# A change to a kernel

A Trainium2 kernel in raw Bass. Each change is traced through the code before it is run; then its result is given, and at the end why.

## The inputs

From the reference program:

~~~python
kernel_name = 'mk_decoder_postln_d1_seqx_r4_331bc4'
~~~

The reference program's inputs, by name, type and shape:

~~~text
x: float32 [16, 112, 1024]
ctx_4096: float32 [16, 375, 1024]
L0_attn_Wqkv: float32 [1024, 768]
L0_attn_bqkv: float32 [768]
L0_attn_Wo: float32 [256, 1024]
L0_attn_bo: float32 [1024]
L0_xattn_Wq: float32 [1024, 1024]
L0_xattn_bq: float32 [1024]
L0_xattn_Wk: float32 [1024, 1024]
L0_xattn_bk: float32 [1024]
L0_ffn_gate_qweight: int32 [128, 2752]
L0_ffn_gate_scales: float32 [8, 2752]
L0_ffn_gate_qzeros: int32 [8, 344]
L0_ffn_gate_g_idx: int32 [1024]
L0_ffn_up_qweight: int32 [128, 2752]
L0_ffn_up_scales: float32 [8, 2752]
L0_ffn_up_qzeros: int32 [8, 344]
L0_ffn_up_g_idx: int32 [1024]
L0_ffn_down_qweight: int32 [344, 1024]
L0_ffn_down_scales: float32 [21, 1024]
L0_ffn_down_qzeros: int32 [21, 128]
L0_ffn_down_g_idx: int32 [2752]
~~~

## The kernel

This version passes the check below. Parts that the changes do not touch are left out, as marked.

~~~python
from contextlib import ExitStack
import numpy as np
import concourse.bass as bass
from concourse import mybir
F32 = mybir.dt.float32
F16 = mybir.dt.float16
BF16 = mybir.dt.bfloat16
I32 = mybir.dt.int32
U32 = mybir.dt.uint32
ALU = mybir.AluOpType
ACT = mybir.ActivationFunctionType
AX = mybir.AxisListType
RMAX = bass.bass_isa.ReduceOp.max
P = 128
EPS = 1e-5
PASSES = ((0, 0), (0, 1), (1, 0))
def decoder_layer(nc, t_in, out):
    x_d, ctx_d = t_in["x"], t_in["ctx_4096"]
    NB, S, D = x_d.shape
    CTX = ctx_d.shape[1]
# ... lines 21 to 24 left out
    KC = D // P
    HC = HD // P
    GB = 4
    NG = NB // GB
    TG = GB * S
    NT = NB * S
    NI = -(-FF // P)
    FP = NI * P
# ... lines 33 to 35 left out
    CP = [min(P, CTX - c * P) for c in range(-(-CTX // P))]
    CC = len(CP)
    XS = 1024.0
# ... lines 39 to 48 left out
    with ExitStack() as ctx:
        def sem(name):
            return ctx.enter_context(nc.semaphore(name))
# ... lines 52 to 55 left out
        def carve(byte, shape, dt):
            size = {F32: 4, I32: 4, U32: 4, F16: 2, BF16: 2}[dt]
            n = int(np.prod(shape)) * size
            assert byte % 4 == 0 and n % 4 == 0 and byte + n <= ARENA, (byte, n)
            v = arena[:, byte // 4:(byte + n) // 4]
            if dt is not F32:
                v = v.bitcast(dt)
            if len(shape) == 2:
                v = v.rearrange("p (a b) -> p a b", b=shape[1])
            elif len(shape) == 3:
                v = v.rearrange("p (a b c) -> p a b c", b=shape[1], c=shape[2])
            elif len(shape) == 4:
                v = v.rearrange("p (a b c d) -> p a b c d", b=shape[1], c=shape[2], d=shape[3])
            return v
        at_x2t = 0
        at_tab = at_x2t + KC * NT * 4
        at_rest = at_tab + 4 * 2 * D + 2 * FP + 2 * 2 * D
# ... lines 73 to 77 left out
        at_ctx = at_m + KC * D * 4
        at_ctxt = at_ctx + 3 * CC * D * 4
        at_pt3 = at_ctxt + KC * CTX * 4
        at_ub = at_pt3 + CC * S * 4
# ... lines 82 to 84 left out
        sel = [carve(at_tab + m * 4 * P, [2, P], BF16) for m in range(2)]
        tabc = [carve(at_tab + 8 * P + s * 8 * P, [2, 2 * P], BF16) for s in range(2)]
        selc = carve(at_tab + 24 * P, [P], BF16)
# ... lines 88 to 99 stand in the diff
        acc_u = carve(at_ctxt, [D], F32)
        part = carve(at_ctxt + 4 * D, [D], F32)
# ... lines 102 to 112 left out
        xs = carve(at_ctx, [GB, D], F32)
        v_sb = carve(at_ctx + GB * D * 4, [GB, HD], F32)
        bo_b = carve(at_ctx + (GB + 1) * D * 4, [D], F32)
        vb_b = carve(at_ctx + (GB + 2) * D * 4, [HD], F32)
        xr = carve(at_ctxt, [2, D], F32)
# ... lines 118 to 126 stand in the diff
        at_tmp = at_ctx + (GB + 2) * D * 4 + HD * 4
        idx_b = carve(at_tmp, [2, D], BF16)
        idx_w = carve(at_tmp + 4 * D, [FF], BF16)
        assert at_tmp + 4 * D + 2 * FF <= at_ctxt
# ... lines 131 to 170 left out
        ident = sb("ident", [P, P], F32)
        ones = sb("ones", [P, 1], F32)
        ident_h = sb("ident_f16", [P, P], F16)
        sp_ = sb("logits", [P, CTX + 1], F32)
        small = sb("small", [P, 192], F32)
        used = [0]
        def col(name, n=1):
            used[0] += n
            return small[:, used[0] - n:used[0]]
        bqk = col("bqk", 2 * HC)
        mx1, nm1, rs1, rc1 = col("mx1", GB), col("nm1", GB), col("rs1", GB), col("rc1", GB)
        st, mv, ve, rstd, mhalf = col("st", 12), col("mv", 2), col("ve"), col("rstd"), col("mhalf")
        bqc, bkc, v2, v2s, c0 = col("bqc", KC), col("bkc", KC), col("v2", KC), col("v2s", KC), col("c0")
        rr, nm3, rs3, rc3 = col("rr", GB), col("nm3"), col("rs3", GB), col("rc3", GB)
        amx, amr, pw, fac = col("amx", 3), col("amr", 3), col("pw", 4), col("fac", 3)
        inv_g, sc_u, inv_d, ghu = col("inv_g"), col("sc_u"), col("inv_d"), col("ghu")
        rowid, nib, four = col("rowid", 1), col("nib", 1), col("masks", KC)
        row8, row21, rq, rsg, rex, rfac = [col(a, n) for a, n in (
            ("row_mod_groups", 1), ("row_mod_down_groups", 1), ("row_int", 3), ("row_sign", 2), ("row_exponent", 2),
# ... lines 190 to 195 stand in the diff
        xmx, xmr, pwx, fx, abv, pwb, fo, ko, kq = [col(a) for a in ("xmx", "xmr", "pwx", "fx", "abv", "pwb", "fo", "ko", "kq")]
# ... lines 197 to 202 stand in the diff
        CT_ACT, CT_DVE = (0, 1, 2, 3, 4, 6), (5, 7)
        NA, ND = len(CT_ACT), len(CT_DVE)
        LOW = 1e-25
# ... lines 206 to 212 left out
        s_xt = sem("xT_in_psum"); s_xh = sem("xT_hi_ready"); s_xl = sem("xT_lo_ready")
# ... lines 214 to 216 left out
        s_xm = sem("x_max_ready"); s_xr1 = sem("x_max_all"); s_xf1 = sem("x_factor_step")
        s_gf = sem("group_factor_step"); s_ko = sem("output_factor")
# ... lines 219 to 226 stand in the diff
        s_ml = sem("m_lo_ready"); s_gl = sem("g_lo_ready"); s_ih = sem("f16_identity"); s_seen2 = sem("wait_seen")
        s_ube = sem("u_rows_copied")
# ... lines 229 to 241 left out
        s_cx = [sem(f"ctx_chunk{c}_in") for c in range(CC)]
        s_ct = sem("ctxT_in_psum"); s_cta = sem("ctxT_even_copied"); s_ctd = sem("ctxT_odd_copied")
        s_g = sem("g_in_psum"); s_ge = sem("g_copied"); s_re = sem("row_term_ready")
# ... lines 245 to 262 left out
        def rows(ap, n):
            return ap[bass.ds(n * S, S), :]
        x_rows = x_d.rearrange("b s d -> (b s) d")
        NLN = 2 * NB
        NGATHER = 3 * NI - 1
        def down_no(i):
            if isinstance(i, int) and i >= NI - 2:
                return NGATHER - NI + i
            return 3 * i + 4
# ... lines 272 to 278 stand in the diff
            for b in range(GB):
                n = g * GB + b
                yield b, n, (lambda k, b=b: has or b + k < GB)
        def wd_parts(i):
            if isinstance(i, int):
                return [wd[:, i, l, :] for l in range(2)]
            return [wd[:, bass.ds(i, 1), l, :].rearrange("p o c -> p (o c)") for l in range(2)]
        T = {}
        @block.vector
        def _(dve):
# ... lines 289 to 316 left out
            def x_max(g):
                for b in range(GB):
                    dve.wait_ge(s_xs[b], 16 * g + 16)
                dve.tensor_reduce(xmx[0:S, :], xs[0:S, :, :].rearrange("p b d -> p (b d)"), AX.X, ALU.max,
                                  apply_absolute_value=True).then_inc(s_xm, 1)
            def x_factor(g):
                k = [0]
                def step(ins):
                    ins.then_inc(s_xf1, 1)
                    k[0] += 1
                    dve.wait_ge(s_xf1, 4 * g + k[0])
# ... lines 328 to 332 left out
            def group_factors(g):
                k = [0]
                def step(ins):
                    ins.then_inc(s_gf, 1)
                    k[0] += 1
                    dve.wait_ge(s_gf, 5 * g + k[0])
# ... lines 339 to 343 left out
            def self_attention(g, more, beside=()):
# ... lines 345 to 358 left out
                dve.reciprocal(rc1[0:S, :], rs1[0:S, :]).then_inc(s_rc, 1)
# ... lines 360 to 394 left out
            def step(ins):
                ins.then_inc(s_t, 1)
                steps[0] += 1
                dve.wait_ge(s_t, steps[0])
            def table_rows():
                dve.wait_ge(s_tin[0], 144)
                for m in range(3):
                    step(dve.tensor_reduce(amx[:, m:m + 1], s_all[:, at_fl[m]:at_fl[m + 1]], AX.X, ALU.max,
                                           apply_absolute_value=True))
# ... lines 404 to 473 left out
            def w_step(ins):
                ins.then_inc(s_wf1, 1)
# ... lines 476 to 483 left out
            def wo_split():
                dve.wait_ge(s_wo, 16)
                dve.tensor_reduce(wmx[:, 2:3], wo.rearrange("p c n -> p (c n)"), AX.X, ALU.max,
                                  apply_absolute_value=True).then_inc(s_wm, 1)
# ... lines 488 to 497 left out
            for h, landed in enumerate((s_w0, s_w1)):
# ... lines 499 to 502 left out
                dve.tensor_reduce(wmx[:, h:h + 1], wqkv[:, h * KC // 2:(h + 1) * KC // 2, :].rearrange("p c f -> p (c f)"),
                                  AX.X, ALU.max, apply_absolute_value=True).then_inc(s_wm, 1)
# ... lines 505 to 532 left out
            def row_term(n, b):
                dve.wait_ge(s_xr3[b % 2], slot_fills(n, b))
                dve.wait_ge(s_yout[b % 2], 16 * NB // 2 + slot_fills(n, b))
                if not known(n, 2):
                    dve.wait_ge(s_x2t, 2 * (n - 1))
                dve.tensor_tensor_reduce(yo[0:S, b % 2, :], xr3[0:S, b % 2, :], u_b[0:S, :], 1.0, 0.0,
                                         ALU.mult, ALU.add, rr[0:S, b:b + 1]).then_inc(s_re, 1)
            def softmax_in(n, b):
                dve.wait_ge(s_re, n + 1)
                dve.tensor_scalar(rr[0:S, b:b + 1], rr[0:S, b:b + 1], c0[0:S, :], D ** -0.5, ALU.add,
# ... lines 543 to 549 stand in the diff
            def context_t(n):
# ... lines 551 to 582 stand in the diff
                for c in range(CC):
                    ins = dve.scalar_tensor_tensor(pt3[0:CP[c], 1, c, :], bk[4][0:CP[c], c * P:c * P + S], XS,
                                                   pt3[0:CP[c], 0, c, :], ALU.mult, ALU.subtract)
                ins.then_inc(s_pl, 1)
            def x2t_lo(n):
                for j in range(2):
                    dve.wait_ge(s_hi, 2 * n + j + 1)
                    dve.scalar_tensor_tensor(x2t[:, 1, 4 * j:4 * j + 4, bass.ds(n * S, S)],
                                             bk[j][:, 0:TG].rearrange("p (a t) -> p a t", a=4), XS,
                                             x2t[:, 0, 4 * j:4 * j + 4, bass.ds(n * S, S)],
                                             ALU.mult, ALU.subtract).then_inc(s_lo, 1)
            def add_attended(n, b):
                y = yo[0:S, b % 2, :]
# ... lines 596 to 602 stand in the diff
                    cols = slice(h * HALF, (h + 1) * HALF)
                    dve.wait_ge(s_at, 2 * n + h + 1)
                    dve.scalar_tensor_tensor(y[:, cols], bk[6 + h][0:S, :], rc3[0:S, b:b + 1],
                                             xr3[0:S, b % 2, cols], ALU.mult, ALU.add).then_inc(s_y3, 1)
            def normalise(n, b):
                y = yo[0:S, b % 2, :]
                norm_stats(y, NB + n, s_y3, 2 * n + 1)
                norm_apply(y, NB + n, s_n)
            def cross_attention(g, more):
                for b, n, has in batches(g, more):
                    softmax_in(n, b)
# ... lines 614 to 624 stand in the diff
                        row_term(n + 1, (b + 1) % GB)
                    if has(2):
                        context_lo(n + 2, (b + 2) % GB, 0)
                        context_lo(n + 2, (b + 2) % GB, 1)
                    if not known(n, 1):
                        x2t_lo(n - 1)
                    if has(2):
                        context_lo(n + 2, (b + 2) % GB, 2)
            k = [0]
            def factor_step(ins):
                ins.then_inc(s_fs, 1)
                k[0] += 1
                dve.wait_ge(s_fs, k[0])
            def largest_of_m(lo, hi, to):
# ... lines 639 to 660 stand in the diff
            dve.tensor_reduce(mag[:, 1:2], v2, AX.X, ALU.max, apply_absolute_value=True).then_inc(s_mm, 1)
            dve.wait_ge(s_mf, 1)
            factor_step(dve.tensor_scalar(magr[:, 0:1], magr[:, 0:1], LOW, None, ALU.max))
            factor_step(dve.scalar_tensor_tensor(magr[:, 1:2], magr[:, 0:1], 1024.0, magr[:, 1:2], ALU.mult, ALU.add))
            factor_step(dve.tensor_scalar(pwg.bitcast(I32), magr.bitcast(I32), 0x7F800000, None, ALU.bitwise_and))
            factor_step(dve.reciprocal(mag, pwg))
            factor_step(dve.tensor_scalar(fm, mag[:, 0:1], 2.0 ** 14, None, ALU.mult))
            FM = k[0]
            factor_step(dve.tensor_scalar(kg, pwg[:, 0:1], mag[:, 1:2], 1 / XS, ALU.mult, ALU.mult))
# ... lines 670 to 677 stand in the diff
                                         ALU.subtract).then_inc(s_ml, 1)
# ... lines 679 to 684 stand in the diff
            row_term(0, 0)
            cross_attention(0, True)
            with dve.Fori(1, NG - 1) as g:
                cross_attention(g, True)
            cross_attention(NG - 1, False)
            normalise(NB - 1, (NB - 1) % 2)
            def dequant(q, kind, s, e):
                w = wbuf[kind]
                if kind < 2:
# ... lines 694 to 697 left out
                    dve.tensor_tensor(w.bitcast(U32).rearrange("p (j n) -> p j n", j=8),
                                      qw[s][kind].unsqueeze(1).to_broadcast([P, 8, P]),
                                      four.bitcast(U32).unsqueeze(2).to_broadcast([P, 8, P]),
                                      ALU.bitwise_and).then_inc(s_dq, 1)
                else:
                    dve.wait_ge(s_qd, 16 * (e + 1))
                    dve.tensor_scalar(w.bitcast(U32), w.bitcast(U32), nib.bitcast(U32), 15,
                                      ALU.logical_shift_right, ALU.bitwise_and).then_inc(s_dq, 1)
# ... lines 706 to 767 left out
        def _(pool):
            pool.memset(ident[:], 1.0).then_inc(s_cc, 1)
            pool.memset(mhalf, -0.5).then_inc(s_const, 1)
            pool.iota(rowid.bitcast(I32), pattern=[[0, 1]], base=0, channel_multiplier=1).then_inc(s_const, 1)
# ... lines 772 to 776 left out
            pool.tensor_copy(ident_h[:], ident[:]).then_inc(s_ih, 1)
# ... lines 778 to 780 left out
            def x_largest(g):
                pool.wait_ge(s_xm, g + 1)
                pool.sem_inc(s_seen2, 1)
                pool.partition_all_reduce(xmr, xmx, P, RMAX).then_inc(s_xr1, 1)
# ... lines 785 to 798 left out
            pool.partition_all_reduce(wmr[:, 0:2], wmx[:, 0:2], P, RMAX).then_inc(s_wr, 1)
            pool.wait_ge(s_wm, 3)
            pool.partition_all_reduce(wmr[:, 2:3], wmx[:, 2:3], P, RMAX).then_inc(s_wr, 1)
# ... lines 802 to 806 left out
            pool.partition_all_reduce(amr, amx, P, RMAX).then_inc(s_amx, 1)
# ... lines 808 to 818 left out
            def m_chunk(e, i):
                m = 2 * e + i
                pool.wait_ge(s_wq[i], 16 * (e + 1))
                pool.tensor_tensor(part.rearrange("p (c x) -> p c x", c=KC), wq[i],
                                   bkc.unsqueeze(2).to_broadcast([P, KC, P]), ALU.mult).then_inc(s_uc, 1)
                for k, w in enumerate((D // 2, D // 4, D // 8)):
                    pool.wait_ge(s_uc, 4 * m + k + 1)
                    to = part[:, 0:w] if w > P else acc_u[:, bass.ds(m * P, P)]
                    pool.tensor_tensor(to, part[:, 0:w], part[:, w:2 * w], ALU.add).then_inc(s_uc, 1)
                pool.wait_ge(s_uc, 4 * m + 4)
                pool.tensor_tensor(part, wk[:, bass.ds(m, 1), :].rearrange("p o d -> p (o d)"),
                                   bqc[:, bass.ds(m, 1)].to_broadcast([P, D]), ALU.mult).then_inc(s_pu, 1)
# ... lines 831 to 837 left out
            def g_lo(k, y, q):
                t = slice(q * 2 * S, (q + 1) * 2 * S)
                pool.wait_ge(s_ge, k + 1)
                pool.tensor_tensor(gtp[:, 1, y, t], g_f, gtp[:, 0, y, t], ALU.subtract).then_inc(s_gl, 1)
            def cross_attention(g, more):
                for b, n, has in batches(g, more):
                    if not known(n, 1):
                        inverse_std(NB + n - 1, S)
# ... lines 846 to 853 stand in the diff
                g_lo(y, y, 0)
            cross_attention(0, True)
            with pool.Fori(1, NG - 1) as g:
                cross_attention(g, True)
            cross_attention(NG - 1, False)
            inverse_std(2 * NB - 1, S)
# ... lines 860 to 880 left out
        def _(act):
            act.sem_inc(s_me, 2)
            def x_hi(g, places):
                for k in places:
                    act.wait_ge(s_xt, KC * g + k + 1)
                    act.activation(xtp[:, 0, KC - 1 - k, :], bk[xt_bank[k % 4]][:, 0:TG], ACT.Identity, scale=fx).then_inc(s_xh, 1)
            def self_attention(g, more):
# ... lines 888 to 892 left out
                if known(g, 1):
                    act.wait_ge(s_wf1, T["fwo"])
                    for c in range(HC):
                        act.activation(wop[:, c, 0, :], wo[:, c, :], ACT.Identity, scale=fww[:, 1:2]).then_inc(s_woh, 1)
# ... lines 897 to 903 left out
                for c in range(HC):
                    act.wait_ge(s_o, HC * g + c + 1)
                    act.activation(otp[:, 0, c, :], bk[3 - c][:, 0:TG], ACT.Identity, scale=fo).then_inc(s_oh, 1)
# ... lines 907 to 911 left out
            for k in range(KC):
# ... lines 913 to 915 left out
                act.activation(wqp[:, c, 0, :], wqkv[:, c, :], ACT.Identity, scale=fww[:, 0:1]).then_inc(s_wph, 1)
# ... lines 917 to 922 left out
            def m_chunk(e, i, more):
                act.wait_ge(s_m, 2 * e + i + 1)
                if more:
                    act.wait_ge(s_uc, 4 * (2 * e + i) + 1)
                    act.dma_start(wq[i], wq_v[:, :, bass.ds((2 * e + 2 + i) * P, P)]).then_inc(s_wq[i], 16)
                act.activation(m32[:, bass.ds(2 * e + i, 1), :].rearrange("p a b -> p (a b)"),
                               psum[:, i * 1024:(i + 1) * 1024], ACT.Identity).then_inc(s_me, 1)
            def x1t_hi(m, b, bank):
                for j in range(2):
                    act.wait_ge(s_x1t, 2 * m + j + 1)
                    act.activation(xtp[:, 0, 4 * j:4 * j + 4, b * S:(b + 1) * S],
                                   bk[bank + j][:, 0:TG].rearrange("p (a t) -> p a t", a=4),
                                   ACT.Identity, scale=XS).then_inc(s_x1h, 1)
            def g_out(k, y, q):
                act.wait_ge(s_g, k + 1)
                act.activation(gtp[:, 0, y, q * 2 * S:(q + 1) * 2 * S], bk[2 + y % 2][:, 0:2 * S], ACT.Identity,
                               scale=kg, bias=v2s[:, y:y + 1])
                if not known(k, 1):
                    act.wait_ge(s_gl, k)
                act.activation(g_f, bk[2 + y % 2][:, 0:2 * S], ACT.Identity, scale=kg,
                               bias=v2s[:, y:y + 1]).then_inc(s_ge, 1)
            def context_t(n, chunks):
                for c in chunks:
                    act.wait_ge(s_ct, KC * n + c + 1)
# ... lines 947 to 957 stand in the diff
                    act.activation(x2t[:, 0, 4 * j:4 * j + 4, bass.ds(n * S, S)],
                                   bk[j][:, 0:TG].rearrange("p (a t) -> p a t", a=4),
                                   ACT.Identity, scale=XS).then_inc(s_hi, 1)
            def probs_hi(n):
                act.wait_ge(s_pt3, n + 1)
                for c in range(CC):
                    ins = act.activation(pt3[0:CP[c], 0, c, :], bk[4][0:CP[c], c * P:c * P + S], ACT.Identity, scale=XS)
                ins.then_inc(s_ph, 1)
# ... lines 966 to 997 left out
            for i in range(2):
                act.wait_ge(s_yout[i], 16 * (NB // 2 + 1))
# ... lines 1000 to 1013 left out
            for c in reversed(range(KC)):
                if c < KC - 2:
                    act.wait_ge(s_ml, KC - 2 - c)
                act.activation(mp[:, c, 0, :], m32[:, c, :], ACT.Identity, scale=fm).then_inc(s_mh, 1)
# ... lines 1018 to 1038 left out
            def hidden(i, t):
# ... lines 1040 to 1043 left out
                act.activation(g_act[0:n, :], bk[t % 2][0:n, 0:TG], ACT.Silu, scale=inv_g[0:n, :]).then_inc(s_si, 1)
# ... lines 1045 to 1071 left out
        def _(pe):
            def transposed_rows(g, places):
                for k in places:
# ... lines 1075 to 1082 left out
                    mm.then_inc(s_xt, 1)
# ... lines 1084 to 1155 left out
            def x1_transposed(m, b, bank):
                pe.wait_ge(s_xs3[b % 2], 8 * (m - b % 2) + 16)
                for j in range(2):
                    for a in range(4):
                        mm = pe.transpose(bk[bank + j][:, a * S:(a + 1) * S],
                                          xs3[0:S, b % 2, (4 * j + a) * P:(4 * j + a + 1) * P], ident[0:S, 0:S])
                    mm.then_inc(s_x1t, 1)
            def m_chunk(e, i):
                pe.wait_ge(s_wq[i], 16 * (e + 1))
                pe.wait_ge(s_me, 2 * e + i + 1)
                for h in range(2):
# ... lines 1167 to 1182 stand in the diff
                pe.matmul(bk[6][:, y:y + 1], acc_v[:, y * P:(y + 1) * P], ones[:], start=True, stop=True)
            pe.matmul(bk[6][0:S, KC:KC + 1], pc[:, 0:1].to_broadcast([P, S]), ones[:], start=True, stop=True).then_inc(s_v2, 1)
            pe.wait_ge(s_uc, 4 * KC)
            for h in range(2):
                mm = pe.matmul(psum[0:S, 2048 + h * HALF:2048 + (h + 1) * HALF], ones[:].to_broadcast([P, S]),
# ... lines 1188 to 1193 left out
            def context_t(n, b, chunks=range(KC)):
                if chunks[0] == 0:
                    pe.wait_ge(s_cl, CC * (n + 1))
# ... lines 1197 to 1202 stand in the diff
                        pe.wait_ge(s_lo, 2 * (n - 1) - 1)
                    if c in (4, 5, 6, 7):
# ... lines 1205 to 1227 left out
            def attended(n, b):
                pe.wait_ge(s_pl, n + 1)
                for h in range(2):
                    product(bk[6 + h][0:S, :], [(pt3[0:CP[r], w, r, :], cxp[b % 2][0:CP[r], a, r, h * HALF:(h + 1) * HALF])
                                                for r in range(CC) for w, a in PASSES]).then_inc(s_at, 1)
            def x2_transposed(n, b):
                pe.wait_ge(s_n, NB + n + 1)
# ... lines 1235 to 1239 left out
            def cross_attention(g, more):
                for b, n, has in batches(g, more):
                    if known(n, 1):
                        context_t_out(0)
                    else:
                        pe.wait_ge(s_x1l, 2 * (n + GB) if more else 2 * NB)
# ... lines 1246 to 1251 stand in the diff
                    if has(2):
                        pe.wait_ge(s_ge, KC + 4 * n)
                        g_chunk(4 * (b % 2) + 1, 1 - b // 2)
                    if has(1):
                        context_t(n + 1, (b + 1) % GB, range(KC // 2, KC))
                    probs_t(n)
                    if has(2):
                        pe.wait_ge(s_ge, KC + 4 * n + 1)
                        g_chunk(4 * (b % 2) + 2, 1 - b // 2)
# ... lines 1261 to 1266 stand in the diff
                        pe.wait_ge(s_ge, KC + 4 * n + 2)
                        g_chunk(4 * (b % 2) + 3, 1 - b // 2)
                    if not known(n, 1):
                        if not known(n, 2):
# ... lines 1271 to 1275 left out
            for c in reversed(range(KC)):
                pe.wait_ge(s_ml, KC - c)
                for y in range(2):
                    for w, a in PASSES:
                        mm = pe.matmul(bk[2 + y][:, 0:2 * S], mp[:, c, w, y * P:(y + 1) * P], xtp[:, a, c, 0:2 * S],
                                       start=(c == KC - 1 and (w, a) == PASSES[0]),
                                       stop=(c == 0 and (w, a) == PASSES[-1]))
                    if c == 0:
                        mm.then_inc(s_g, 1)
            for y in range(2, KC):
                pe.wait_ge(s_ge, y - 1)
                g_chunk(y, 0)
            pe.wait_ge(s_ube, 1)
            cross_attention(0, True)
            with pe.Fori(1, NG - 1) as g:
                cross_attention(g, True)
            cross_attention(NG - 1, False)
            def free_banks(q):
                if not isinstance(q, int) or q > 0:
                    pe.wait_ge(s_wf, q)
            def gather_strips(q, pieces):
                free_banks(q)
                for j in range(8):
# ... lines 1299 to 1301 left out
                    for m, table, lo, hi in pieces:
                        to, of = out, table[rows_, m, :]
                        if hi - lo < P:
                            to = out.rearrange("p (h c) -> p h c", h=2)[:, :, lo:hi]
                            of = of.rearrange("p (h c) -> p h c", h=2)[:, :, 0:hi - lo]
# ... lines 1307 to 1343 left out
            pe.wait_ge(s_y3, 2 * NB)
# ... lines 1345 to 1347 left out
            pe.wait_ge(s_lo, 2 * (NB - 1) + 1)
            x2_transposed(NB - 1, 1)
            gather_gu(1, 1, 0, 0)
            pe.wait_ge(s_lo, 2 * NB + 1)
# ... lines 1352 to 1376 left out
        def _(sp):
# ... lines 1378 to 1407 left out
            def load_group(g):
                sp.wait_ge(s_xt, KC * g)
# ... lines 1410 to 1424 left out
            for m in range(2):
                sp.dma_start(idx_d[m * D:(m + 1) * D].rearrange("(p c) -> p c", p=P),
                             x_bf[0][:, m * KC:(m + 1) * KC]).then_inc(s_ixo, 16)
            sp.dma_start(idx_d[2 * D:].rearrange("(p c) -> p c", p=64), x_bf[1][0:64, 0:NX[1]]).then_inc(s_ixo, 16)
            self_attention(NG - 2, False, True)
            sp.wait_ge(s_ixo, 48)
# ... lines 1431 to 1442 left out
            for m in range(2):
                sp.dma_start(tabr_d[m, 3 * GU:, :].rearrange("g n -> (g n)").rearrange("(p c) -> p c", p=64),
# ... lines 1445 to 1463 stand in the diff
            def load_rows(m, b):
# ... lines 1465 to 1470 stand in the diff
                    sp.dma_start(cx[:, c, :], ctx_rows[bass.ds(base, P), :]).then_inc(s_cx[c], 16)
                    return
                even = CP[c] // 16 * 16
                sp.dma_start(cx[0:even, c, :], ctx_rows[bass.ds(base, even), :]).then_inc(s_cx[c], 16)
# ... lines 1475 to 1484 stand in the diff
            sp.dma_start(tab_d[0:3 * GD, :], dtab_d[0:3 * GD, :]).then_inc(s_tin[2], 16)
# ... lines 1486 to 1493 stand in the diff
                load_rows(m, m % 2)
            next_ctx(2)
            def cross_attention(g, loop):
                for b in range(GB):
                    n = g * GB + b
                    if loop or n + 2 < NB:
# ... lines 1500 to 1506 left out
                    if known(n, NB) and n == NB - 1:
                        sp.wait_ge(s_l, NB)
                        load_chunk(0, 0, P)
                        load_chunk(1, 1, P)
                    sp.wait_ge(s_n, NB + n + 1)
                    sp.dma_start(rows(x2_d, n), yo[0:S, b % 2, :]).then_inc(s_yout[b % 2], 16)
            def load_chunk(i, s, w):
                for m, name in enumerate(("gate", "up")):
                    to = qw[s][m][:, 0:w] if w == P else qw[s][0][:, m * w:(m + 1) * w]
                    sp.dma_start(to, t_in[f"L0_ffn_{name}_qweight"][:, bass.ds(i * P, w)].bitcast(
                        U32)).then_inc(s_qw[s], 16)
                for r in range(4):
                    for lo, hi in ((0, 3 * GU), (3 * GU, 4 * GU)):
                        at = 0 if lo == 0 else P
                        sp.dma_start(tabc[s][32 * r + lo:32 * r + hi, :, at:at + w],
                                     tabr_d[:, lo:hi, bass.ds(i * P, w)].rearrange("m g c -> g m c")).then_inc(s_tc[s], 16)
# ... lines 1523 to 1526 left out
            def load_down(i, w):
                rows8 = t_in["L0_ffn_down_qweight"][bass.ds(i * (P // 8), w // 8), :]
                sp.dma_start(wbuf[2].bitcast(I32)[0:w, :], rows8.unsqueeze(1).to_broadcast([w // 8, 8, D])).then_inc(s_qd, 16)
                sp.dma_start(selc, seld_d[bass.ds(i, 1)].rearrange("o q c -> q (o c)")).then_inc(s_sc, 16)
# ... lines 1531 to 1557 left out
            sp.wait_ge(s_yout[(NB - 1) % 2], 16 * (NB + 1))
            sp.wait_ge(s_lo, 2 * NB + 1)
# ... lines 1560 to 1573 left out
            def load_tile(tile, s):
                sp.dma_start(ht[s].rearrange("p i l c -> p (i l c)"),
                             h_d[bass.ds(tile, 1)].rearrange("o p i l c -> p (o i l c)")).then_inc(s_ht[s], 16)
            def load_x2(tile, s):
                sp.dma_start(xf[s], x2_d[bass.ds(tile * P, P), :]).then_inc(s_xf[s], 16)
# ... lines 1579 to 1582 left out
            def down_tile(tile, s, more):
# ... lines 1584 to 1589 left out
                sp.dma_start(out_rows[bass.ds(tile * P, P), :], yf[s]).then_inc(s_fin[s], 16)
# ... lines 1591 to 1600 left out
def kernel(**inputs):
# ... lines 1602 to 1607 left out
    for name in _INS:
        a = _np.ascontiguousarray(inputs[name])
        arrays[f"in_{name}"] = a
        t_in[name] = nc.dram_tensor(f"in_{name}", a.shape, _mybir.dt.from_np(a.dtype), kind="ExternalInput").ap()
# ... lines 1612 to 1615 left out
~~~

## The check

Each version is built for the chip and then run in the instruction-level simulator with its race detector on. The run must end, and the outputs must be finite and agree with the reference within bounds. A version can fail by a data race, a semaphore race, a deadlock, NaN or inf, wrong values, a read of memory that it has not written, or a refusal by the build. The simulator fills memory that was never written with NaN and refuses most reads of bytes that still belong to an earlier tile.

## Change 1, to the kernel above

~~~diff
--- before.py
+++ after.py
@@ -88,12 +88,7 @@
         tab_d = carve(at_tab + 28 * P, [D], BF16)
         xr3 = carve(at_tab + 28 * P + 2 * D, [2, D], F32)
         g_f = carve(at_tab + 28 * P + 10 * D, [2 * S], F32)
-        at_cf = at_tab + 28 * P + 10 * D + 8 * S
-        cmall = carve(at_cf, [NB, 2], F32)
-        cm16, cr16 = carve(at_cf + 8 * NB, [NB], F32), carve(at_cf + 12 * NB, [NB], F32)
-        facs = carve(at_cf + 16 * NB, [NB, 3], F32)
-        cur = carve(at_cf + 28 * NB, [GB, 3], F32)
-        assert at_cf + 28 * NB + 12 * GB <= at_rest
+        assert at_tab + 28 * P + 10 * D + 8 * S <= at_rest
         yo = carve(at_yo, [2, D], F32)
         xtp = carve(at_xt, [2, KC, TG], F16)
         gtp = carve(at_gt, [2, KC, TG], F16)
@@ -118,9 +113,6 @@
         xs3 = carve(at_xs, [2, D], F32)
         cx = carve(at_ctx, [CC, D], F32)
         cxp = [carve(at_ctx + (1 + i) * CC * D * 4, [2, CC, D], F16) for i in range(2)]
-        stage = [carve(at_ctx + i * CC * D * 4, [CC, D], F32) for i in range(3)]
-        STAGED = list(range(1, NB)) + [0]
-        assert (NB - 1) % 3 == 0
         cxt = carve(at_ctxt, [2, KC, CTX], F16)
         pt3 = carve(at_pt3, [2, CC, S], F16)
         u_b = carve(at_ub, [D], F32)
@@ -190,6 +182,8 @@
             ("row_factor", 2))]
         mgp, mag, magr, pwg = col("mgp", 3), col("mag", 2), col("magr", 2), col("pwg", 2)
         fm, kg, ig = col("fm"), col("kg"), col("ig")
+        cmx, cm1, pwc = col("cmx", CC + 1), col("cm1"), col("pwc")
+        fc, il, ia = col("fc", GB), col("il", GB), col("ia", GB)
         pc = col("pc", KC)
         wmx, wmr, pww, fww = col("wmx", 3), col("wmr", 3), col("pww", 2), col("fww", 2)
         kw, kwo, k4 = col("kw"), col("kwo"), col("k4")
@@ -197,6 +191,7 @@
         assert used[0] <= 192, used[0]
         psum = ctx.enter_context(nc.psum_tensor("psum", [P, 8 * 512], F32))
         bk = [psum[:, i * 512:(i + 1) * 512] for i in range(8)]
+        rows_of_max = (bk[7][:, 0:P], bk[2][:, 0:P])
         bkh = [b.bitcast(F16).rearrange("p (l c) -> p l c", l=2) for b in bk]
         xt_bank = (0, 1, 6, 7)
         ct_bank = (0, 1, 6, 7)
@@ -219,8 +214,7 @@
         s_x1t = sem("x1T_in_psum"); s_x1h = sem("x1T_hi_ready"); s_x1l = sem("x1T_lo_ready")
         s_xs3 = [sem(f"x1_rows_in{i}") for i in range(2)]; s_xr3 = [sem(f"x1_residual_in{i}") for i in range(2)]
         s_ch = sem("ctx_hi_ready"); s_cl = sem("ctx_lo_ready"); s_cm = sem("ctx_max_ready")
-        s_cr = sem("ctx_max_all"); s_cf = sem("ctx_factor_step"); s_pk = sem("ctx_factor_picked")
-        s_sg = [sem(f"ctx_staged{i}") for i in range(3)]; s_sm = sem("ctx_max_step"); s_ixo = sem("safe_indices_out")
+        s_cr = sem("ctx_max_rows_in_psum"); s_cs = sem("ctx_max_step"); s_cf = sem("ctx_factor_step"); s_ixo = sem("safe_indices_out")
         s_sc = sem("down_selection_in"); s_selo = sem("down_selection_out")
         s_ub = sem("u_rows_in_psum"); s_pv = sem("bqbk_parts"); s_pu = sem("bqWk_parts"); s_uc = sem("Wqbk_parts")
         s_mm = sem("m_max_step"); s_mf = sem("m_max_all"); s_fs = sem("m_factor_step"); s_mh = sem("m_hi_ready")
@@ -272,7 +266,7 @@
         def is_last(i):
             return isinstance(i, int) and i == NI - 1
         def chunk_in(n, c):
-            return (32 if c == CC - 1 else 16) * n
+            return (32 if c == CC - 1 else 16) * (n + 1)
         def known(n, limit):
             return isinstance(n, int) and n < limit
         def batches(g, has):
@@ -543,7 +537,7 @@
                                   ALU.mult).then_inc(s_rb, 1)
                 dve.wait_ge(s_l, n + 1)
                 dve.wait_ge(s_rb, n + 1)
-                dve.tensor_scalar(sp_[0:S, 0:CTX], bk[5][0:S, 0:CTX], cur[0:S, b, 2:3], rr[0:S, b:b + 1],
+                dve.tensor_scalar(sp_[0:S, 0:CTX], bk[5][0:S, 0:CTX], il[0:S, b:b + 1], rr[0:S, b:b + 1],
                                   ALU.mult, ALU.add).then_inc(s_le, 1)
                 dve.wait_ge(s_le, n + 1)
                 dve.tensor_reduce(nm3[0:S, :], sp_[0:S, 0:CTX], AX.X, ALU.max, negate=True).then_inc(s_lm, 1)
@@ -551,32 +545,33 @@
                 for c in CT_DVE:
                     dve.wait_ge(s_ct, KC * n + c + 1)
                     dve.tensor_copy(cxt[:, :, c, :], bkh[ct_bank[c % 4]][:, :, 0:CTX]).then_inc(s_ctd, 1)
-            def context_max(k):
-                n, of = STAGED[k], stage[k % 3]
-                dve.wait_ge(s_sg[k % 3], 64 * (k // 3 + 1))
-                dve.tensor_reduce(cmall[:, n, 0:1], of[:, 0:CC - 1, :].rearrange("p c d -> p (c d)"), AX.X, ALU.max,
-                                  apply_absolute_value=True)
-                dve.tensor_reduce(cmall[0:CP[-1], n, 1:2], of[0:CP[-1], CC - 1, :], AX.X, ALU.max,
-                                  apply_absolute_value=True).then_inc(s_sm, 1)
-            c_steps = [0]
-            def c_step(ins):
-                ins.then_inc(s_cf, 1)
-                c_steps[0] += 1
-                dve.wait_ge(s_cf, c_steps[0])
-            def context_factors():
-                dve.wait_ge(s_cr, 1)
-                c_step(dve.tensor_scalar(cr16, cr16, LOW, None, ALU.max))
-                c_step(dve.tensor_scalar(cr16.bitcast(I32), cr16.bitcast(I32), 0x7F800000, None, ALU.bitwise_and))
-                c_step(dve.tensor_scalar(facs[:, :, 1], cr16, 2.0 ** -14 / XS, None, ALU.mult))
-                c_step(dve.reciprocal(cm16, cr16))
-                c_step(dve.tensor_scalar(facs[:, :, 0], cm16, 2.0 ** 14, None, ALU.mult))
-                dve.tensor_copy(cur[:, 0:2, 0:2], facs[:, 0:2, 0:2]).then_inc(s_pk, 2)
-            def pick_factors(n, b):
-                one = facs[:, n, :] if isinstance(n, int) else facs[:, bass.ds(n, 1), :].rearrange("p a b -> p (a b)")
-                dve.tensor_copy(cur[:, b, :], one).then_inc(s_pk, 1)
+            def context_max(n, c):
+                dve.wait_ge(s_cx[c], chunk_in(n, c))
+                ins = dve.tensor_reduce(cmx[0:CP[c], c:c + 1], cx[0:CP[c], c, :], AX.X, ALU.max,
+                                        apply_absolute_value=True)
+                if c == CC - 1:
+                    ins.then_inc(s_cs, 1)
+                    dve.wait_ge(s_cs, n + 1)
+                    dve.tensor_reduce(cm1, cmx, AX.X, ALU.max).then_inc(s_cm, 1)
+            def context_largest(n):
+                dve.wait_ge(s_cr, n + 1)
+                dve.tensor_reduce(pwc, rows_of_max[0 if known(n, 2) else 1], AX.X, ALU.max).then_inc(s_cf, 1)
+            def context_factor(n, b, undo=True):
+                k = [1]
+                def step(ins):
+                    ins.then_inc(s_cf, 1)
+                    k[0] += 1
+                    dve.wait_ge(s_cf, 4 * n + k[0])
+                dve.wait_ge(s_cf, 4 * n + 1)
+                step(dve.tensor_scalar(pwc.bitcast(I32), pwc.bitcast(I32), 0x7F800000, None, ALU.bitwise_and))
+                if undo:
+                    dve.tensor_scalar(il[:, b:b + 1], pwc, ig, None, ALU.mult)
+                dve.tensor_scalar(ia[:, b:b + 1], pwc, 2.0 ** -14 / XS, None, ALU.mult)
+                step(dve.reciprocal(fc[:, b:b + 1], pwc))
+                step(dve.tensor_scalar(fc[:, b:b + 1], fc[:, b:b + 1], 2.0 ** 14, None, ALU.mult))
             def context_lo(n, b, c):
                 dve.wait_ge(s_ch, CC * n + c + 1)
-                dve.scalar_tensor_tensor(cxp[b % 2][0:CP[c], 1, c, :], cx[0:CP[c], c, :], cur[0:CP[c], b, 0:1],
+                dve.scalar_tensor_tensor(cxp[b % 2][0:CP[c], 1, c, :], cx[0:CP[c], c, :], fc[0:CP[c], b:b + 1],
                                          cxp[b % 2][0:CP[c], 0, c, :], ALU.mult, ALU.subtract).then_inc(s_cl, 1)
             def probs_lo(n):
                 dve.wait_ge(s_ph, n + 1)
@@ -596,7 +591,7 @@
                 dve.wait_ge(s_ex3, n + 1)
                 dve.reciprocal(rc3[0:S, b:b + 1], rs3[0:S, b:b + 1]).then_inc(s_rc3, 1)
                 dve.wait_ge(s_rc3, 2 * n + 1)
-                dve.tensor_scalar(rc3[0:S, b:b + 1], rc3[0:S, b:b + 1], cur[0:S, b, 1:2], None,
+                dve.tensor_scalar(rc3[0:S, b:b + 1], rc3[0:S, b:b + 1], ia[0:S, b:b + 1], None,
                                   ALU.mult).then_inc(s_rc3, 1)
                 dve.wait_ge(s_rc3, 2 * n + 2)
                 for h in range(2):
@@ -614,11 +609,18 @@
                     if not known(n, 1):
                         normalise(n - 1, (b + 1) % 2)
                     if has(2):
-                        pick_factors(n + 2, (b + 2) % GB)
+                        context_max(n + 2, 0)
                     if has(1):
                         context_t(n + 1)
+                    if has(2):
+                        context_max(n + 2, 1)
                     probs_lo(n)
+                    if has(2):
+                        context_max(n + 2, 2)
                     add_attended(n, b)
+                    if has(2):
+                        context_largest(n + 2)
+                        context_factor(n + 2, (b + 2) % GB)
                     if more:
                         x1t_lo(n + GB, b, 4)
                     if has(1):
@@ -639,22 +641,23 @@
                 dve.wait_ge(s_me, 2 + hi)
                 factor_step(dve.tensor_reduce(mgp[:, to:to + 1], m32[:, lo:hi, :].rearrange("p a b -> p (a b)"), AX.X,
                                               ALU.max, apply_absolute_value=True))
-            c_step(dve.memset(cmall.rearrange("p n k -> p (n k)"), 0.0))
-            for k_ in range(12):
-                context_max(k_)
+            factor_step(dve.memset(cmx, 0.0))
+            factor_step(dve.memset(cmx[:, CC:], LOW))
+            for c in range(CC):
+                context_max(0, c)
+            context_largest(0)
+            context_factor(0, 0, False)
             x1t_lo(0, 0, 4)
             x1t_lo(1, 1, 6)
             largest_of_m(0, 5, 0)
-            for k_ in range(12, NB):
-                context_max(k_)
-            dve.wait_ge(s_sm, NB)
-            dve.tensor_reduce(cm16, cmall, AX.X, ALU.max).then_inc(s_cm, 1)
             x1t_lo(2, 2, 4)
             x1t_lo(3, 3, 6)
-            largest_of_m(5, 7, 1)
-            context_factors()
             for c in range(CC):
                 context_lo(0, 0, c)
+            for c in range(CC):
+                context_max(1, c)
+            largest_of_m(5, 7, 1)
+            context_largest(1)
             largest_of_m(7, 8, 2)
             dve.tensor_reduce(mag[:, 0:1], mgp, AX.X, ALU.max).then_inc(s_mm, 1)
             dve.wait_ge(s_v2e, 1)
@@ -670,8 +673,7 @@
             factor_step(dve.tensor_scalar(v2s, v2, mag[:, 1:2], 2.0 ** 14, ALU.mult, ALU.mult))
             factor_step(dve.tensor_scalar(ig, pwg[:, 1:2], 2.0 ** -28 * D ** -0.5, None, ALU.mult))
             T["fm"], T["g"] = FM, k[0]
-            c_step(dve.tensor_scalar(facs[:, :, 2], facs[:, :, 1], ig, XS * 2.0 ** 14, ALU.mult, ALU.mult))
-            c_step(dve.tensor_copy(cur[:, 0:2, 2:3], facs[:, 0:2, 2:3]))
+            dve.tensor_scalar(il[:, 0:1], ia[:, 0:1], ig, XS * 2.0 ** 14, ALU.mult, ALU.mult)
             for c in reversed(range(KC)):
                 dve.wait_ge(s_mh, KC - c)
                 dve.scalar_tensor_tensor(mp[:, c, 1, :], m32[:, c, :], fm, mp[:, c, 0, :], ALU.mult,
@@ -679,6 +681,7 @@
             context_t(0)
             dve.wait_ge(s_ub, 1)
             dve.tensor_copy(u_b[0:S, :], psum[0:S, 2048:3072]).then_inc(s_ube, 1)
+            context_factor(1, 1)
             for c in range(CC):
                 context_lo(1, 1, c)
             dve.wait_ge(s_ube, 1)
@@ -846,8 +849,6 @@
                     if has(2):
                         for k in range(4):
                             g_lo(KC + 4 * n + k, 4 * (b % 2) + k, 1 - b // 2)
-            pool.wait_ge(s_cm, 1)
-            pool.partition_all_reduce(cr16, cm16, P, RMAX).then_inc(s_cr, 1)
             pool.wait_ge(s_mm, 2)
             pool.partition_all_reduce(magr, mag, P, RMAX).then_inc(s_mf, 1)
             for y in range(KC):
@@ -947,11 +948,9 @@
                     act.activation(cxt[:, :, c, :], bkh[ct_bank[c % 4]][:, :, 0:CTX], ACT.Identity).then_inc(s_cta, 1)
             def context_hi(n, b, c):
                 if c == 0:
-                    act.wait_ge(s_pk, n + 1)
-                if not known(n, 1):
-                    act.wait_ge(s_cx[c], chunk_in(n, c))
+                    act.wait_ge(s_cf, 4 * n + 4)
                 act.activation(cxp[b % 2][0:CP[c], 0, c, :], cx[0:CP[c], c, :], ACT.Identity,
-                               scale=cur[0:CP[c], b, 0:1]).then_inc(s_ch, 1)
+                               scale=fc[0:CP[c], b:b + 1]).then_inc(s_ch, 1)
             def x2t_hi(n):
                 for j in range(2):
                     act.wait_ge(s_x2t, 2 * n + j + 1)
@@ -1167,16 +1166,24 @@
                     mm = product(bk[2 * i + h], [(wq[i][:, c, :], wk[:, c, h * HALF:(h + 1) * HALF])
                                                  for c in range(KC)])
                 mm.then_inc(s_m, 1)
+            def largest_of_context(n):
+                pe.wait_ge(s_cm, n + 1)
+                pe.matmul(rows_of_max[0 if known(n, 2) else 1], cm1[:, 0:1].to_broadcast([P, P]), ident[:],
+                          start=True, stop=True).then_inc(s_cr, 1)
             with pe.Fori(0, KC // 2 - 1) as e:
                 for i in range(2):
                     m_chunk(e, i)
+            largest_of_context(0)
             for i in range(2):
                 if i:
                     pe.wait_ge(s_x1l, 4)
                 x1_transposed(2 * i, 2 * i, 4)
+                if i == 0:
+                    pe.wait_ge(s_cf, 1)
                 x1_transposed(2 * i + 1, 2 * i + 1, 6)
                 m_chunk(KC // 2 - 1, i)
             pe.wait_ge(s_x1l, 2 * GB)
+            largest_of_context(1)
             pe.wait_ge(s_pv, 5)
             pe.wait_ge(s_pu, 2 * KC)
             for y in range(KC):
@@ -1197,6 +1204,7 @@
                 for c in chunks:
                     if c == 2 and known(n, 1):
                         pe.wait_ge(s_v2e, 1)
+                        pe.wait_ge(s_cf, 4 + 1)
                     elif c == 2 and not known(n, 2):
                         pe.wait_ge(s_y3, 2 * (n - 1))
                     if c == 0 and not known(n, 2):
@@ -1246,6 +1254,8 @@
                     logits(n, b)
                     if has(2):
                         pe.wait_ge(s_ge, KC + 4 * n - 1)
+                        if not known(n, 1):
+                            pe.wait_ge(s_cf, 4 * (n + 1) + 1)
                         g_chunk(4 * (b % 2), 1 - b // 2)
                     if has(1):
                         context_t(n + 1, (b + 1) % GB, range(KC // 2))
@@ -1261,6 +1271,9 @@
                     if has(1):
                         context_t_out(n + 1)
                     attended(n, b)
+                    if has(2):
+                        pe.wait_ge(s_ge, KC + 4 * n + 3)
+                        largest_of_context(n + 2)
                     if more:
                         x1_transposed(n + GB, b, 4)
                     if has(2):
@@ -1445,19 +1458,6 @@
                              z_bf[0][64 * m:64 * m + 64, :]).then_inc(s_tabo, 16)
             sp.dma_start(dtab_d[3 * GD:, :].rearrange("g n -> (g n)").rearrange("(p c) -> p c", p=P),
                          z_bf[1]).then_inc(s_tabo, 16)
-            ctx_rows = ctx_d.rearrange("b s d -> (b s) d")
-            def stage_ctx(k):
-                n, to = STAGED[k], stage[k % 3]
-                if k >= 3:
-                    sp.wait_ge(s_sm, k - 2)
-                base, even = n * CTX, CP[-1] // 16 * 16
-                for at in range(0, CTX - CP[-1], P):
-                    sp.dma_start(to[:, at // P, :], ctx_rows[base + at:base + at + P, :]).then_inc(s_sg[k % 3], 16)
-                at = CTX - CP[-1]
-                for lo, hi in ((0, even), (even, CP[-1])):
-                    sp.dma_start(to[lo:hi, CC - 1, :], ctx_rows[base + at + lo:base + at + hi, :]).then_inc(s_sg[k % 3], 16)
-            sp.wait_ge(s_xt, KC * NG)
-            stage_ctx(0)
             self_attention(NG - 1, False, False)
             for i in range(2):
                 sp.wait_ge(s_yout[i], 16 * (NB // 2 + 1))
@@ -1465,6 +1465,7 @@
                 sp.dma_start(xs3[0:S, b % 2, :], rows(x1_d, m)).then_inc(s_xs3[b % 2], 16)
             def load_residual(n, b):
                 sp.dma_start(xr3[0:S, b % 2, :], rows(x1_d, n)).then_inc(s_xr3[b % 2], 16)
+            ctx_rows = ctx_d.rearrange("b s d -> (b s) d")
             def load_ctx(n, c):
                 base = n * CTX + c * P
                 if c < CC - 1:
@@ -1475,10 +1476,12 @@
                 sp.dma_start(cx[even:CP[c], c, :], ctx_rows[bass.ds(base + even, CP[c] - even), :]).then_inc(s_cx[c], 16)
             def next_ctx(n):
                 for c in range(CC):
-                    sp.wait_ge(s_cl, CC * (n - 1) + c + 1)
+                    if not (isinstance(n, int) and n == 0):
+                        sp.wait_ge(s_cl, CC * (n - 1) + c + 1)
                     load_ctx(n, c)
             for m in range(2):
                 load_rows(m, m)
+            next_ctx(0)
             sp.wait_ge(s_t, T["sel"])
             sp.dma_start(seld_d.rearrange("i q c -> q i c"), sel_w.rearrange("p (i c) -> p i c", c=P)).then_inc(s_selo, 16)
             sp.wait_ge(s_tabo, 16 * 12)
@@ -1486,8 +1489,6 @@
             sp.dma_start(tab_d[64:64 + GD, :], dtab_d[3 * GD:, :]).then_inc(s_tin[2], 16)
             for n in range(2):
                 load_residual(n, n)
-            for k in range(1, NB):
-                stage_ctx(k)
             next_ctx(1)
             for m in range(4, 6):
                 sp.wait_ge(s_x1t, 2 * m - 2)
~~~

### Trace

**Step 1. Inventory in diff order.**
- Carves: `cmall`, `cm16`, `cr16`, `facs`, `cur` leave the table area. `stage` and `STAGED` leave.
- `small` columns: adds `cmx` (CC+1), `cm1`, `pwc`, `fc`, `il`, `ia`.
- `rows_of_max`: 128 columns of bank 7 or of bank 2.
- Semaphores: `s_pk`, `s_sg`, `s_sm` go. `s_cs` comes. `s_cr` is now raised by PE.
- `chunk_in`: n becomes n+1.
- DVE: `softmax_in` uses `il`; `context_max`, `context_largest` and `context_factor` are rewritten; `context_lo` uses `fc`; `add_attended` uses `ia`; loop and prologue are reordered.
- Pool: loses the `cr16` reduce.
- ACT: `context_hi` waits `s_cf >= 4n+4`, with no `s_cx` wait.
- PE: `largest_of_context`, plus `s_cf` waits for banks 7 and 2.
- SP: staging goes, `next_ctx(0)` comes.

**Step 2. Column space.** The code's `4 * j` slices give KC = 8, and chunks 0, 1, 2 give CC = 3. The carves of `v_sb` and `bo_b` suggest HD = 256 and HC = 2. The sum is bqk 4, four GB groups 16, stats 17, bias group 33, rr group 13, scale group 13, inv group 4, row group 21, m group 9, fm group 3, new 18, pc 8, w group 10, k group 3, x group 9. The total is 181, below `assert used[0] <= 192`. A larger HC of 4 would add 4 and still fit.

**Step 3. Are all bytes of `cmx` written before the reduce?** `factor_step(dve.memset(cmx, 0.0))` and the LOW memset of column 3 each wait on `s_fs`. The last chunk writes only rows 0:CP[2]; the others keep 0. The reduce to `cm1` is at least 1e-25 on all 128 rows, so neither NaN nor a zero divisor arises. The two extra steps shift `k[0]`, but `T["fm"]` and `T["g"]` are taken from it afterwards.

**Step 4. The matmul.** `cm1[:, 0:1].to_broadcast([P, P])` is stationary and `ident` is moving: out[m, j] = cm1[j], on every m. The DVE maximum over 128 columns yields the same value on all partitions. The output is 128 fp32, within one bank. Both operands are fp32 in SBUF, and DVE reads a single PSUM input. A broadcast stationary operand already appears as `pc[:, 0:1].to_broadcast([P, S])`. `ident` was used earlier by PE transposes.

**Step 5. `s_cf` arithmetic.** For n = 0: largest 1, then steps wait for 2, 3, 4. For n = 1: largest 5, and much later 6, 7, 8. For n = 2: 9 to 12. `context_factor` starts at k = 1 and waits `4 * n + k[0]`, which agrees. Only DVE increments it. ACT waits 4 for n = 0 and 8 for n = 1. The last step to write `fc` is the fourth, so the scale is complete when ACT reads it.

**Step 6. Are `ia` and `il` safe without their own increment?** `ia` is followed by two counted DVE steps that are waited for; VectorE is strict FIFO by the Trainium skill (TensorE: Matmul & The Clock Gate). `il` for n = 0 is `ia * ig * XS * 2^14` = pwc·ig, the same as the undo branch. `ig` was waited for by `factor_step`. Later waited-for work, such as `s_ube`, separates `il` from `softmax_in`. Slots b cycle modulo 4, so slot (n+2)%4 last served n-2. `context_largest(1)` overwrites `pwc` only after factor 0 has read it, and factor 1 reads it before largest 2.

**Step 7. DMA counts.** Each n adds 16 to `s_cx[0]` and `s_cx[1]`, 32 to `s_cx[2]`. With `next_ctx(0)` now a real load, n = 0 needs 16/16/32, and n = 1 needs 32/32/64. `chunk_in(n)` gives just that. Can two loads mix on one count? Load n waits `s_cl >= CC*(n-1)+c+1`, and that `context_lo(n-1, c)` follows the maximum that waited for the full count, so only one n per chunk is in flight.

**Step 8. Reuse of `cx`.** Its readers are the maximum (DVE), `context_hi` (ACT) and `context_lo` (DVE). Lo waits on `s_ch`, so hi is done, and the maximum is earlier on DVE. The dropped ACT wait on `s_cx[c]` is replaced by `s_cf`, raised after DVE waited on all three chunks. `next_ctx(0)` overwrites `xs`, but it sits after both `s_yout` waits, hence after self-attention's rows have left. The removed `s_xt` wait belonged to the earlier staging.

**Step 9. Bank 7 in the prologue.** `largest_of_context(0)` waits `s_cm >= 1`, which depends on SP's post-self-attention load and on DVE, so old readers are gone. DVE reads it, `s_cf` = 1, and PE waits for that before `x1_transposed(1, 1, 6)` writes banks 6 and 7. The second one follows `s_x1l >= 8`, so ACT and DVE have left bank 7. Its next writer is `context_t(0)` at c = 3; at c = 2 PE waits `s_cf >= 5`. The bank is free at both ends.

**Step 10. Bank 2 in the loop.** In batch n, g chunks 0 and 2 use bank 2, 1 and 3 bank 3. Chunk 2 evacuated makes `s_ge` = KC+4n+3, the value awaited before `largest_of_context(n + 2)`. Does chunk 3 come first? No, the diff context puts it after `x1_transposed`; it uses bank 3. Batch n+1 chunk 0 waits `4 * (n + 1) + 1` with its own n: for n = 1 that is 9 = largest(2) read. For n = 0 the maxima were in bank 7, so the skip is right. In a middle trip, n = 5, PE waits 25 = 4·6+1, set in batch 4. At n = NB-3 the last maximum is read before DVE continues; PE's later tail waits `s_y3 >= 2 * NB`.

**Step 11. Prologue deadlock?** PE stops at `s_cm` 1 after six m chunks. DVE needs `s_cx`, from SP, which needs only x1 out. DVE then waits `s_cr` 1, given. `x1t_lo(0)` and `(1)` follow, and PE's `s_x1l >= 4` is met. `largest_of_m(0, 5)` needs five ACT evacuations, already made. `context_lo(0)` releases `next_ctx(1)`, then `context_max(1)` and PE's second maximum. SP's own waits before it are on table work. `context_factor(1, 1)` comes after `s_mh`, context_t(0) and `s_ub`; ACT lines 1018 to 1038 are left out, so the position of `context_hi(1)` is unseen.

**Step 12. Loop deadlock?** DVE batch n: maxima of n+2 need `next_ctx(n+2)`, released by `context_lo(n+1)` in batch n-1. SP's batch tail waits `s_n >= NB+n+1`, which `normalise(n)` meets at the head of DVE batch n+1, before `context_max(n+3, 0)`. PE issues the maximum after `attended(n)`, which needs `probs_lo(n)`, before `context_largest`. All three chunk maxima also precede it. `x1_transposed(n + GB)` and `x1t_lo` both follow it on their queues. One place stays unseen: ACT must run `g_out` of chunk 2 before `context_hi(n+2)`, since the factor now depends on `s_ge` KC+4n+3. Lines 966 to 997 are left out; SP lines 1500 to 1506 likewise.

**Step 13. Leftovers.** `cm1` is rewritten only after `s_cr`. Pool no longer touches the maxima, and no printed wait on `s_pk`, `s_sm` or `s_sg` remains. `has` is false for the last two batches on PE and DVE alike, so counts match.

**Step 14. Weighing.** No printed line produces a fault. The riskiest new access is the maximum written into bank 2 mid-loop, closed by `pe.wait_ge(s_ge, KC + 4 * n + 3)` before and the `s_cf` wait ahead of chunk 0 after. The residual doubt is a deadlock through ACT's hidden order. The forecast is a pass.

Verdict before the run: it passes the check (chance of passing: 87 in 100).

### Result

The version passed the check. It also gave the right result on a Trainium2 chip.

## Why change 1 passed

A near version failed with a data race:

~~~text
PsumBankConflict: PSUM bank conflict (core 0): Activation READ(psum) and the earlier PE WRITE(psum) both use PSUM bank 2, partitions 0-31, and nothing orders them: the earlier instruction is PE instruction #1437 and engine Activation is only synchronized with PE instructions through #1433.
Prior Instruction I-5461 :  PE Matmult wait:S[ctx_max_ready]>=2 out=[dt.float32@psum_set+1280:[[4096, 128], [1, 128]]] in=[dt.float32@ident_set:[[128, 128], [1, 128]], dt.float32@small_set+137:[[192, 128], [0, 128]]] start_tensor_calc=True stop_tensor_calc=True tile_size=(128, 128) tile_position=(0, 0)  update:S[ctx_max_rows_in_psum]++1
[cut]
~~~

From that version to this one (the hunks that bear on the fault; 3 others are left out):

~~~diff
--- before.py
+++ after.py
@@ -192,5 +192,5 @@
         psum = ctx.enter_context(nc.psum_tensor("psum", [P, 8 * 512], F32))
         bk = [psum[:, i * 512:(i + 1) * 512] for i in range(8)]
-        rows_of_max = (bk[7][:, 0:P], bk[2][:, 2 * P:3 * P])
+        rows_of_max = (bk[7][:, 0:P], bk[2][:, 0:P])
         bkh = [b.bitcast(F16).rearrange("p (l c) -> p l c", l=2) for b in bk]
         xt_bank = (0, 1, 6, 7)
@@ -554,12 +554,14 @@
                     dve.wait_ge(s_cs, n + 1)
                     dve.tensor_reduce(cm1, cmx, AX.X, ALU.max).then_inc(s_cm, 1)
+            def context_largest(n):
+                dve.wait_ge(s_cr, n + 1)
+                dve.tensor_reduce(pwc, rows_of_max[0 if known(n, 2) else 1], AX.X, ALU.max).then_inc(s_cf, 1)
             def context_factor(n, b, undo=True):
-                k = [0]
+                k = [1]
                 def step(ins):
                     ins.then_inc(s_cf, 1)
                     k[0] += 1
                     dve.wait_ge(s_cf, 4 * n + k[0])
-                dve.wait_ge(s_cr, n + 1)
-                step(dve.tensor_reduce(pwc, rows_of_max[0 if known(n, 1) else 1], AX.X, ALU.max))
+                dve.wait_ge(s_cf, 4 * n + 1)
                 step(dve.tensor_scalar(pwc.bitcast(I32), pwc.bitcast(I32), 0x7F800000, None, ALU.bitwise_and))
                 if undo:
@@ -1164,5 +1169,5 @@
             def largest_of_context(n):
                 pe.wait_ge(s_cm, n + 1)
-                pe.matmul(rows_of_max[0 if known(n, 1) else 1], cm1[:, 0:1].to_broadcast([P, P]), ident[:],
+                pe.matmul(rows_of_max[0 if known(n, 2) else 1], cm1[:, 0:1].to_broadcast([P, P]), ident[:],
                           start=True, stop=True).then_inc(s_cr, 1)
             with pe.Fori(0, KC // 2 - 1) as e:
@@ -1179,4 +1184,5 @@
                 m_chunk(KC // 2 - 1, i)
             pe.wait_ge(s_x1l, 2 * GB)
+            largest_of_context(1)
             pe.wait_ge(s_pv, 5)
             pe.wait_ge(s_pu, 2 * KC)
@@ -1199,4 +1205,5 @@
                     if c == 2 and known(n, 1):
                         pe.wait_ge(s_v2e, 1)
+                        pe.wait_ge(s_cf, 4 + 1)
                     elif c == 2 and not known(n, 2):
                         pe.wait_ge(s_y3, 2 * (n - 1))
@@ -1248,4 +1255,6 @@
                     if has(2):
                         pe.wait_ge(s_ge, KC + 4 * n - 1)
+                        if not known(n, 1):
+                            pe.wait_ge(s_cf, 4 * (n + 1) + 1)
                         g_chunk(4 * (b % 2), 1 - b // 2)
                     if has(1):
@@ -1264,4 +1273,5 @@
                     attended(n, b)
                     if has(2):
+                        pe.wait_ge(s_ge, KC + 4 * n + 3)
                         largest_of_context(n + 2)
                     if more:
@@ -1286,5 +1296,4 @@
                     if c == 0:
                         mm.then_inc(s_g, 1)
-            largest_of_context(1)
             for y in range(2, KC):
                 pe.wait_ge(s_ge, y - 1)
~~~

The change reduces each maximum through a PE matmul whose result shares a PSUM bank with other work. The near version put n = 1 in `bk[2][:, 2 * P:3 * P]`, issued right after the `s_g` matmuls, while ACT's `g_out` reads `bk[2 + y % 2][:, 0:2 * S]`. The message pins this: `ctx_max_ready` >= 2 is n = 1, and psum_set+1280 is 1024 + 256, bank 2, column 256. Disjoint columns gave no protection. The ACT instruction is likely `g_out`; it is not named.

Here n = 1 goes to bank 7 after `pe.wait_ge(s_x1l, 2 * GB)`, and `context_t(0)` may reuse banks 6 and 7 only after `pe.wait_ge(s_cf, 4 + 1)`. In the loop `pe.wait_ge(s_ge, KC + 4 * n + 3)` proves chunk 2 has left bank 2. The wait for `4 * (n + 1) + 1` proves DVE has read the maximum before the next chunk 0. Removing only one of these loop waits is not run.

The rule: two engines in one bank and 32-partition quadrant must be ordered whatever the columns. The message applies it, and the Trainium skill (PSUM — Partial Sum Buffer) states the same.

The trace in hindsight. The forecast was right. Steps 9 and 10 decided it: both ends of the use of banks 7 and 2 were closed by named waits, and 8, 5, 9, 25 and `KC + 4 * n + 3` recount correctly. Step 13 is false in "`has` is false for the last two batches": `b + k < GB` makes `has(2)` false there, but `has(1)` is still true at NB - 2. Step 2 guessed HC = 2; small_set+137 for `cm1` fits it, as 133 columns plus four of `cmx` precede it. Steps 11 and 12 left ACT's order in left-out lines and SP's too; the pass settles the deadlock doubt.

To carry over. When a small matmul result is placed in free columns of a PSUM bank that another engine still reads, check a wait for the last reader before it and a wait for its own reader before the bank's next writer, by bank and not by column.
